# A change to a kernel

A Trainium2 kernel in Tile for eight cores. Each change is traced through the code before it is run; then its result is given, and at the end why.

## The inputs

From the reference program:

~~~python
kernel_name = 'mk_macaron_d1_jaxref_r8_17dc33'
~~~

The reference program's inputs, by name, type and shape, before any split over the cores:

~~~text
L0_attn_x: bfloat16 [8, 512, 128]
L0_attn_W_attn: bfloat16 [384, 128]
L0_attn_W_proj: bfloat16 [128, 128]
L0_attn_lora_attn_A: bfloat16 [128, 64]
L0_attn_lora_attn_B: bfloat16 [64, 384]
L0_attn_lora_proj_A: bfloat16 [128, 64]
L0_attn_lora_proj_B: bfloat16 [64, 128]
L0_attn_bn_gamma: bfloat16 [384]
L0_attn_bn_beta: bfloat16 [384]
L0_ffn_gate_w: bfloat16 [32, 128]
L0_ffn_gate_up_w: bfloat16 [32, 128, 128]
L0_ffn_down_w: bfloat16 [32, 128, 64]
~~~

## The kernel

This version passes the check below.

~~~python
import concourse.bass as bass
import concourse.tile as tile
from concourse import mybir
from concourse.masks import make_identity
F32 = mybir.dt.float32
BF16 = mybir.dt.bfloat16
ALU = mybir.AluOpType
ACT = mybir.ActivationFunctionType
AX = mybir.AxisListType
PSUM = bass.MemoryType.PSUM
EPS = 1e-5
NEG = -1.0e30
P = 128
def input_shard_spec():
    eight = ("core_a", "core_b", "hbm")
    return {"L0_attn_x": (eight, None, None),
            "L0_ffn_gate_up_w": (None, eight, None),
            "L0_ffn_down_w": (None, None, eight)}
def kernel(tc, ins, outs):
    nc = tc.nc
    x_in = ins["L0_attn_x"]
    out = outs[0]
    groups = [list(range(8))]
    from contextlib import ExitStack
    from types import SimpleNamespace
    with ExitStack() as st:
        cst = st.enter_context(tc.sbuf_pool(name="cst", bufs=1))
        wk = st.enter_context(tc.sbuf_pool(name="wk", bufs=1))
        rot = st.enter_context(tc.sbuf_pool(name="rot", bufs=8))
        pg = st.enter_context(tc.tile_pool(name="pg", bufs=2, space=PSUM))
        pu = st.enter_context(tc.tile_pool(name="pu", bufs=3, space=PSUM))
        py = st.enter_context(tc.tile_pool(name="py", bufs=1, space=PSUM))
        pm = st.enter_context(tc.tile_pool(name="pm", bufs=2, space=PSUM))
        x_sb = cst.tile([P, 2, 2, 128], BF16, name="x_sb")
        nc.sync.dma_start(out=x_sb[:].rearrange("p h i c -> p h (i c)"),
                          in_=x_in[0].rearrange("(h p i) c -> p h (i c)", h=2, i=2))
        wgu = cst.tile([P, 2, 2, 128], BF16, name="wgu")
        gu_d = ins["L0_ffn_gate_up_w"]
        for t in range(2):
            nc.sync.dma_start(out=wgu[:, t].rearrange("p b h -> p (b h)"),
                              in_=gu_d[:, t * 8:(t + 1) * 8, :].rearrange("e (k b) h -> e k (b h)", k=4))
        gate_sb = cst.tile([32, 128], BF16, name="gate_sb")
        nc.sync.dma_start(out=gate_sb[:], in_=ins["L0_ffn_gate_w"][:, :])
        dwn = cst.tile([P, 32, 8], BF16, name="dwn")
        with nc.allow_non_contiguous_dma("short rows"):
            nc.sync.dma_start(out=dwn[:], in_=ins["L0_ffn_down_w"].rearrange("e h d -> h e d"))
        wat = cst.tile([P, 3, 128], BF16, name="wat")
        la = cst.tile([P, 64], BF16, name="la")
        lb = cst.tile([64, 384], BF16, name="lb")
        wpr = cst.tile([P, 128], BF16, name="wpr")
        pa = cst.tile([P, 64], BF16, name="pa")
        pb = cst.tile([64, 128], BF16, name="pb")
        gam = cst.tile([P, 3], BF16, name="gam")
        bet = cst.tile([P, 3], BF16, name="bet")
        def load_attn():
            nc.sync.dma_start(out=wat[:], in_=ins["L0_attn_W_attn"].rearrange("(i j) c -> i j c", j=3))
            nc.sync.dma_start(out=la[:], in_=ins["L0_attn_lora_attn_A"][:, :])
            nc.sync.dma_start(out=lb[:], in_=ins["L0_attn_lora_attn_B"][:, :])
            nc.sync.dma_start(out=wpr[:], in_=ins["L0_attn_W_proj"][:, :])
            nc.sync.dma_start(out=pa[:], in_=ins["L0_attn_lora_proj_A"][:, :])
            nc.sync.dma_start(out=pb[:], in_=ins["L0_attn_lora_proj_B"][:, :])
            with nc.allow_non_contiguous_dma("gamma/beta"):
                nc.sync.dma_start(out=gam[:], in_=ins["L0_attn_bn_gamma"].rearrange("(g p) -> p g", p=P))
                nc.sync.dma_start(out=bet[:], in_=ins["L0_attn_bn_beta"].rearrange("(g p) -> p g", p=P))
        nc.scalar.preload_act_table_set("natural_log_exp_and_others")
        ident = cst.tile([P, 128], BF16, name="ident")
        make_identity(nc, ident[:])
        cmat = cst.tile([P, 128], BF16, name="cmat")
        nc.gpsimd.tensor_scalar_add(cmat[:], ident[:], -1.0 / 128)
        epsb = cst.tile([P, 1], F32, name="epsb")
        nc.gpsimd.memset(epsb[:], EPS)
        mhalf = cst.tile([P, 4], F32, name="mhalf")
        nc.gpsimd.memset(mhalf[:], -0.5)
        identf = cst.tile([P, 128], F32, name="identf")
        msk = cst.tile([P, 2, 2, 128], BF16, name="msk")
        def late_consts():
            nc.gpsimd.tensor_copy(identf[:], ident[:])
            nc.gpsimd.memset(msk[:], 0.0)
            for i in range(2):
                for k in range(2):
                    nc.gpsimd.affine_select(out=msk[:, i, k, :], in_=msk[:, i, k, :], pattern=[[-1, 128]],
                                            compare_op=ALU.is_ge, fill=NEG, base=(0 if k <= i else -1),
                                            channel_multiplier=1)
        wT = [cst.tile([P, 8, 2, 128], BF16, name=f"wT{t}") for t in range(2)]
        dT = cst.tile([P, 8, 2, 128], BF16, name="dT")
        myw = [cst.tile([P, 2, 128], BF16, name=f"myw{t}") for t in range(2)]
        myd = cst.tile([P, 2, 128], BF16, name="myd")
        def prep_w(t, copy):
            ps = (pg, pu)[t].tile([P, 2, 128], BF16, tag="gu"[t], name=f"wt{t}")
            for b in range(2):
                nc.tensor.transpose(ps[:, b, :], wgu[:, t, b, :], ident[:])
            copy(myw[t][:], ps[:])
        pd = pg.tile([P, 2, 128], BF16, tag="g")
        def prep_d_pe():
            dwv = dwn[:].rearrange("h e (k b) -> h b (e k)", k=4)
            for b in range(2):
                nc.tensor.transpose(pd[:, b, :], dwv[:, b, :], ident[:])
        def share(cc, sem, dst, src):
            return cc.remote_dma_broadcast_einops(
                dst[:].rearrange("p r b h -> p r (b h)"), src[:].rearrange("p b h -> p (b h)"),
                remote_sem=sem, repeat="R p f -> S p R f")
        def ln_stats(src, n, nm):
            st6 = wk.tile([P, n, 6], F32, name="st6" + nm)
            mv = wk.tile([P, n, 2], F32, name="mv" + nm)
            for i in range(n):
                nc.vector.bn_stats(out=st6[:, i, :], in_=src[i])
            for i in range(n):
                nc.vector.bn_aggr(out=mv[:, i, :], in_=st6[:, i, :])
            return mv
        def ln_rstd(mv, n, nm, on_act):
            rs = wk.tile([P, n], F32, name="rs" + nm)
            nmr = wk.tile([P, n], F32, name="nmr" + nm)
            if on_act:
                lv = wk.tile([P, n], F32, name="lv" + nm)
                nc.scalar.activation(lv[:], mv[:, :, 1], ACT.Ln, bias=epsb[:])
                nc.scalar.activation(rs[:], lv[:], ACT.Exp, scale=-0.5)
            else:
                ve = wk.tile([P, n], F32, name="ve" + nm)
                nc.vector.tensor_scalar_add(ve[:], mv[:, :, 1], EPS)
                nc.gpsimd.tensor_tensor(rs[:], ve[:], mhalf[:, :n], op=ALU.pow)
            if on_act:
                ln_nmr(mv, rs, nmr)
            return rs, nmr
        def ln_nmr(mv, rs, nmr):
            nc.vector.scalar_tensor_tensor(nmr[:], mv[:, :, 0], -1.0, rs[:], op0=ALU.mult, op1=ALU.mult)
        def ln_apply(src, mv, rs, nmr, o, zT, nm, engs=("dve", "act")):
            z = wk.tile([P, 2, 128], BF16, name="z" + nm)
            def norm():
                for i in range(2):
                    k = o + i
                    if engs[i] == "act":
                        nc.scalar.activation(z[:, i, :], src[k], ACT.Identity, bias=nmr[:, k:k + 1],
                                             scale=rs[:, k:k + 1])
                    else:
                        eng = nc.vector if engs[i] == "dve" else nc.gpsimd
                        eng.tensor_scalar(z[:, i, :], src[k], mv[:, k, 0:1], rs[:, k:k + 1],
                                          op0=ALU.subtract, op1=ALU.mult)
            def flip(copy=nc.vector.tensor_copy):
                pz = pm.tile([P, 2, 128], BF16, tag="m")
                for i in range(2):
                    nc.tensor.transpose(pz[:, i, :], z[:, i, :], ident[:])
                copy(zT, pz[:].rearrange("p i t -> p (i t)"))
            return norm, flip
        gateT = cst.tile([P, 32], BF16, name="gateT")
        gateC = cst.tile([P, 2, 32], BF16, name="gateC")
        def router(n, nm, zTs, gT, use_exp, rs=None):
            r = {}
            def logits():
                r["pl"] = pl = pm.tile([P, n, 32], F32, tag="m", name="pl" + nm)
                for i in range(n):
                    for k, g in enumerate(gT):
                        nc.tensor.matmul(pl[:, i, :], zTs[i // 2][:, (i % 2) * 128:(i % 2 + 1) * 128], g,
                                         start=(k == 0), stop=(k == len(gT) - 1))
            def top8():
                pl = r["pl"]
                r["m8"] = m8 = wk.tile([P, n, 8], F32, name="m8" + nm)
                r["rep"] = wk.tile([P, n, 32], F32, name="rep" + nm)
                r["lg"] = lg = wk.tile([P, n, 32], F32, name="lg" + nm)
                r["wbs"] = [None] * (n // 2)
                for i in range(n):
                    nc.vector.max(out=m8[:, i, :], in_=pl[:, i, :])
                if rs is not None:
                    for i in range(n):
                        nc.vector.tensor_scalar(lg[:, i, :], pl[:, i, :], m8[:, i, 0:1], rs[:, i:i + 1],
                                                op0=ALU.subtract, op1=ALU.mult)
                else:
                    nc.vector.tensor_tensor(lg[:], pl[:], m8[:, :, 0:1].to_broadcast([P, n, 32]), op=ALU.subtract)
            def match():
                for i in range(n):
                    nc.vector.match_replace(out=r["rep"][:, i, :], in_to_replace=r["m8"][:, i, :],
                                            in_values=r["pl"][:, i, :], imm_value=NEG)
            def act():
                r["ex"] = ex = wk.tile([P, n, 32], F32, name="ex" + nm)
                if use_exp:
                    r["ins"] = nc.scalar.activation(ex[:], r["lg"][:], ACT.Exp)
                else:
                    r["th"] = th = wk.tile([P, n, 32], F32, name="th" + nm)
                    r["ins"] = nc.scalar.activation(th[:], r["lg"][:], ACT.Tanh, scale=0.5)
            def weights1():
                if not use_exp:
                    th, ex = r["th"], r["ex"]
                    dn = wk.tile([P, n, 32], F32, name="dn" + nm)
                    nc.gpsimd.tensor_scalar(dn[:], th[:], -1.0, 1.0, op0=ALU.mult, op1=ALU.add)
                    nc.vector.reciprocal(dn[:], dn[:])
                    nc.vector.scalar_tensor_tensor(ex[:], th[:], 1.0, dn[:], op0=ALU.add, op1=ALU.mult)
            def mask():
                ex = r["ex"]
                nc.vector.scalar_tensor_tensor(ex[:], r["rep"][:], 0.1 * NEG, ex[:], op0=ALU.is_lt, op1=ALU.mult)
            def total():
                r["sm"] = sm = wk.tile([P, n], F32, name="sm" + nm)
                nc.vector.tensor_reduce(out=sm[:], in_=r["ex"][:], axis=AX.X, op=ALU.add)
            def inverse():
                nc.vector.reciprocal(r["sm"][:], r["sm"][:])
            def expand(hh):
                r["cbx"] = cbx = wk.tile([P, 2, 32, 4], BF16, name=f"cbx{nm}{hh}")
                for i in range(2):
                    nc.vector.tensor_scalar(cbx[:, i], r["ex"][:, 2 * hh + i].unsqueeze(2).to_broadcast([P, 32, 4]),
                                            r["sm"][:, 2 * hh + i:2 * hh + i + 1], None, op0=ALU.mult)
            def spread(hh):
                pw = pm.tile([P, 2, 128], BF16, tag="m", name=f"pw{nm}{hh}")
                for i in range(2):
                    nc.tensor.transpose(pw[:, i, :], r["cbx"][:, i].rearrange("p e k -> p (e k)"), ident[:])
                wbc = wk.tile([P, 256], BF16, name=f"wbc{nm}{hh}")
                nc.vector.tensor_copy(wbc[:], pw[:].rearrange("p i t -> p (i t)"))
                r["wbs"][hh] = wbc
            return SimpleNamespace(r=r, logits=logits, top8=top8, match=match, act=act, weights1=weights1, mask=mask,
                                   total=total, inverse=inverse, expand=expand, spread=spread)
        def ffn_front(jj, zT, act_u):
            g = pg.tile([P, 2, 256], F32, tag="g")
            u = pu.tile([P, 2, 256], F32, tag="u")
            for b in range(2):
                nc.tensor.matmul(g[:, b, :], wT[jj % 2][:, jj // 2, b, :], zT, start=True, stop=True)
            for b in range(2):
                nc.tensor.matmul(u[:, b, :], wT[jj % 2][:, 4 + jj // 2, b, :], zT, start=True, stop=True)
            s = rot.tile([P, 2, 256], BF16, tag="s")
            last = nc.scalar.activation(s[:], g[:], ACT.Silu)
            t = rot.tile([P, 2, 256], BF16, tag="t")
            if act_u:
                ub = rot.tile([P, 2, 256], BF16, tag="ub")
                nc.scalar.copy(ub[:], u[:])
                nc.vector.tensor_tensor(t[:], s[:], ub[:], op=ALU.mult)
            else:
                nc.vector.tensor_tensor(t[:], s[:], u[:], op=ALU.mult)
            return t, last
        def ffn_h(t, wbc, pool_h):
            h = rot.tile([P, 2, 256], BF16, tag="h")
            eng = nc.gpsimd if pool_h else nc.vector
            eng.tensor_tensor(h[:], t[:], wbc[:].unsqueeze(1).to_broadcast([P, 2, 256]), op=ALU.mult)
            return h
        def ffn_y(jj, h, y, first):
            for b in range(2):
                for i in range(2):
                    nc.tensor.matmul(y[:, i, :], h[:, b, i * 128:(i + 1) * 128], dT[:, jj, b, :],
                                     start=(first and jj == 0 and b == 0 and i == 0),
                                     stop=(jj == 7 and b == 1), skip_group_check=True)
        LAG_H = 1
        ORDERED = {mybir.EngineType.PE, mybir.EngineType.DVE, mybir.EngineType.Activation}
        ALL4 = ORDERED | {mybir.EngineType.Pool}
        def ffn_stream(zTs, wbs, y, started, hooks, pool_h, act_u, lag, h_from=(1, 1)):
            ts, hs = [], {}
            last = None
            for n in range(20):
                if n < 16:
                    t, last = ffn_front(n % 8, zTs[n // 8], n in act_u)
                    ts.append(t)
                due = [m for m in range(16) if max(m + LAG_H, h_from[m // 8]) == n]
                for m in due:
                    if m not in pool_h:
                        hs[m] = ffn_h(ts[m], wbs()[m // 8], False)
                for f in hooks.get(n, ()):
                    f()
                for m in due:
                    if m in pool_h:
                        hs[m] = ffn_h(ts[m], wbs()[m // 8], True)
                for m in range(16):
                    if m + lag[m] == n:
                        ffn_y(m % 8, hs[m], y[m // 8], not started and m < 8)
            return last
        x_t = [x_sb[:, 0, 0, :], x_sb[:, 0, 1, :], x_sb[:, 1, 0, :], x_sb[:, 1, 1, :]]
        xT = wk.tile([P, 512], BF16, name="xT")
        zTa = [wk.tile([P, 256], BF16, name=f"zTa{h}") for h in range(2)]
        y1 = py.tile([P, 2, 2, 128], F32, tag="y", name="y1")
        ys = [y1[:, h] for h in range(2)]
        warm = pg.tile([P, 128], F32, tag="g", name="warm")
        def busy(n, w=None, cols=128):
            for _ in range(n):
                if w is None:
                    nc.tensor.matmul(warm[:], ident[:], ident[:], start=True, stop=True)
                else:
                    nc.tensor.matmul(w[:, :cols], ident[:], xT[:, :cols], start=True, stop=True)
        order = tc.manual_schedule(engines=ALL4)
        order.__enter__()
        st6 = wk.tile([P, 4, 6], F32, name="st6a")
        mv = wk.tile([P, 4, 2], F32, name="mva")
        busy(3)
        px = pm.tile([P, 4, 128], BF16, tag="m")
        for i in range(4):
            nc.tensor.transpose(px[:, i, :], x_t[i], ident[:])
        prep_w(0, nc.scalar.copy)
        prep_w(1, nc.scalar.copy)
        nc.scalar.copy(xT[:], px[:].rearrange("p i t -> p (i t)"))
        for i in range(4):
            nc.vector.bn_stats(out=st6[:, i, :], in_=x_t[i])
        ps = pm.tile([P, 32], BF16, tag="m")
        nc.tensor.transpose(ps[:], gate_sb[:], ident[:32, :32])
        nc.vector.tensor_copy(gateT[:], ps[:])
        busy(4)
        pc = pu.tile([P, 32], F32, tag="u")
        nc.tensor.matmul(pc[:], cmat[:], gateT[:], start=True, stop=True)
        for i in range(4):
            nc.vector.bn_aggr(out=mv[:, i, :], in_=st6[:, i, :])
        nc.vector.tensor_copy(gateC[:, 0, :], pc[:])
        nc.vector.tensor_tensor(gateC[:, 1, :], pc[:], gateC[:, 0, :], op=ALU.subtract)
        rs, nmr = ln_rstd(mv, 4, "a", True)
        r1 = router(4, "a", [xT[:, 0:256], xT[:, 256:512]], [gateC[:, 0, :], gateC[:, 1, :]], True, rs)
        an0, af0 = ln_apply(x_t, mv, rs, nmr, 0, zTa[0][:], "a0")
        an1, af1 = ln_apply(x_t, mv, rs, nmr, 2, zTa[1][:], "a1", ("pool", "pool"))
        an0()
        busy(5)
        r1.logits()
        r1.top8()
        busy(6)
        prep_d_pe()
        af0(nc.scalar.copy)
        nc.vector.tensor_scalar_mul(myd[:], pd[:], 0.5)
        r1.match()
        with tc.collective(replica_groups=groups, shared_outs=[wT[0][:], wT[1][:], dT[:]], sems=3) as cc:
            sems = cc.sems
            incs = [share(cc, sems[t], wT[t], myw[t]) for t in range(2)]
            an1()
            incs.append(share(cc, sems[2], dT, myd))
            trigger = cc.last_trigger
            cc.wait_inc(sems[0], incs[0], acquire=[wT[0][:]])
            late_consts()
            cc.wait_inc(sems[1], incs[1], acquire=[wT[1][:]])
            cc.wait_inc(sems[2], incs[2], acquire=[dT[:]])
        with tc.issue_after(trigger.ins):
            load_attn()
        r1.act()
        ld0 = nc.scalar.preload_act_table_set("silu_and_others")
        nc.tensor.matmul(y1[:].rearrange("p h i c -> p (h i c)"), ident[:],
                         x_sb[:].rearrange("p h i c -> p (h i c)"),
                         start=True, stop=False, skip_group_check=True)
        busy(5)
        af1()
        r1.mask()
        r1.total()
        r1.inverse()
        r1.expand(0)
        wmT = cst.tile([P, 128, 3], BF16, name="wmT")
        wcT = cst.tile([P, 128], BF16, name="wcT")
        wmTf = wmT[:].rearrange("p i j -> p (i j)")
        lpT = cst.tile([64, 2, 128], BF16, name="lpT")
        wmpT = cst.tile([P, 128], BF16, name="wmpT")
        def prep_a0():
            ps = pm.tile([64, 2, 128], BF16, tag="m")
            nc.tensor.transpose(ps[:, 0, :], la[:], ident[:])
            nc.tensor.transpose(ps[:, 1, :], pa[:], ident[:])
            nc.scalar.copy(lpT[:], ps[:])
        def prep_a1():
            ps = pm.tile([P, 3, 128], F32, tag="m")
            for j in range(3):
                nc.tensor.matmul(ps[:, j, :], wat[:, j, :], ident[:], start=True, stop=False)
                nc.tensor.matmul(ps[:, j, :], lb[:, j * 128:(j + 1) * 128], lpT[:, 0, :], start=False, stop=True)
            nc.scalar.copy(wmT[:].rearrange("p i j -> p j i"), ps[:])
        def prep_p1():
            ps = pm.tile([P, 128], F32, tag="m")
            nc.tensor.matmul(ps[:], wpr[:], ident[:], start=True, stop=False)
            nc.tensor.matmul(ps[:], pb[:], lpT[:, 1, :], start=False, stop=True)
            nc.scalar.copy(wmpT[:], ps[:])
        def prep_p2():
            ps = pm.tile([P, 128], F32, tag="m")
            nc.tensor.matmul(ps[:], wpr[:], wmpT[:], start=True, stop=True)
            nc.scalar.copy(wcT[:], ps[:])
        gqk = cst.tile([P, 2], F32, name="gqk")
        gbv = cst.tile([P, 2], F32, name="gbv")
        vp = [wk.tile([P, 2, 130], BF16, name=f"vp{h}") for h in range(2)]
        def prep_bn():
            nc.gpsimd.tensor_tensor(gqk[:, 0:1], gam[:, 0:1], gam[:, 1:2], op=ALU.mult)
            nc.gpsimd.tensor_tensor(gqk[:, 1:2], bet[:, 0:1], gam[:, 1:2], op=ALU.mult)
            nc.gpsimd.tensor_scalar_mul(gqk[:], gqk[:], float(128 ** -0.5))
            nc.gpsimd.tensor_copy(gbv[:, 0:1], gam[:, 2:3])
            nc.gpsimd.tensor_copy(gbv[:, 1:2], bet[:, 2:3])
            for h in range(2):
                nc.gpsimd.memset(vp[h][:, :, 128:129], 1.0)
        xq = wk.tile([P, 512], F32, name="xq")
        xkv = wk.tile([P, 2, 512], BF16, name="xkv")
        bst = wk.tile([P, 3, 2, 6], F32, name="bst")
        zTb = [wk.tile([P, 256], BF16, name=f"zTb{h}") for h in range(2)]
        def project(h, c):
            pool, tag = (((pm, "m"), (pu, "u"), (pu, "u")), ((pg, "g"), (pg, "g"), (pm, "m")))[h][c]
            ps = pool.tile([P, 256], F32, tag=tag, name=f"qkv{h}{c}")
            nc.tensor.matmul(ps[:], wmTf[:, c * 128:(c + 1) * 128], zTb[h][:], start=True, stop=True)
            return ps
        def evacuate(h, c, ps):
            if c == 0:
                nc.scalar.copy(xq[:, h * 256:(h + 1) * 256], ps[:])
            else:
                nc.scalar.copy(xkv[:, c - 1, h * 256:(h + 1) * 256], ps[:])
        def count(h, c, ps):
            nc.vector.bn_stats(out=bst[:, c, h, :], in_=ps[:])
        srcs = [[ys[h][:, i, :] for i in range(2)] for h in range(2)]
        ra = {}
        def ln2a_stats():
            ra["mv"] = ln_stats(srcs[0], 2, "b0")
            ra["rs"] = ln_rstd(ra["mv"], 2, "b0", False)
        def ln2a_norm():
            ln_nmr(ra["mv"], *ra["rs"])
            n, ra["flip"] = ln_apply(srcs[0], ra["mv"], *ra["rs"], 0, zTb[0][:], "b0")
            n()
        LAG1 = (5, 5, 5, 5, 5, 4, 3, 3, 5, 5, 4, 4, 4, 5, 4, 3)
        ffn_stream([zTa[0][:], zTa[1][:]], lambda: r1.r["wbs"], ys, True, {
            0: [lambda: r1.spread(0)], 1: [lambda: r1.expand(1)], 2: [lambda: r1.spread(1)],
            4: [prep_a0],
            5: [prep_a1],
            7: [prep_bn],
            16: [lambda: nc.scalar.preload_act_table_set("natural_log_exp_and_others"), ln2a_stats],
        }, (0, 1, 2, 5, 7, 9, 11, 13, 14), (7, 9, 10, 11, 13), LAG1)
        w1 = pg.tile([P, 512], F32, tag="g", name="w1")
        prep_p1()
        busy(1, w1, 512)
        prep_p2()
        mvb = ln_stats(srcs[1], 2, "b1")
        rsb, nmrb = ln_rstd(mvb, 2, "b1", True)
        ln2a_norm()
        nb, fb = ln_apply(srcs[1], mvb, rsb, nmrb, 0, zTb[1][:], "b1")
        nb()
        busy(5, w1, 512)
        ra["flip"](nc.scalar.copy)
        fb()
        pa_ = [project(0, c) for c in range(3)]
        pb_ = [project(1, c) for c in range(2)]
        for c in range(3):
            count(0, c, pa_[c])
            evacuate(0, c, pa_[c])
        pb_.append(project(1, 2))
        for c in range(3):
            count(1, c, pb_[c])
            evacuate(1, c, pb_[c])
        w2 = pu.tile([P, 512], F32, tag="u", name="w2")
        busy(16, w2, 512)
        every = wk.tile([P, 8, 3, 12], F32, name="every")
        with tc.collective(replica_groups=groups, shared_outs=[every[:]], sems=1) as cc:
            (recv,) = cc.sems
            inc = cc.remote_dma_broadcast_einops(
                every[:].rearrange("p r c s -> p r (c s)"), bst[:].rearrange("p c h s -> p (c h s)"),
                remote_sem=recv, repeat="R p f -> S p R f")
            cc.wait_inc(recv, inc, acquire=[every[:]])
        x1 = [wk.tile([P, 2, 128], F32, name=f"x1{h}") for h in range(2)]
        for h in range(2):
            nc.scalar.copy(x1[h][:], ys[h][:])
        gs = wk.tile([P, 3, 2], F32, name="gs")
        for c in range(3):
            nc.vector.bn_aggr(out=gs[:, c, :], in_=every[:, :, c, :])
        mneg = wk.tile([P, 1], F32, name="mneg")
        nc.vector.tensor_scalar_mul(mneg[:], gs[:, 0, 0:1], -1.0)
        var = wk.tile([P, 3], F32, name="var")
        rstd = wk.tile([P, 3], F32, name="rstd")
        nc.scalar.activation(var[:], gs[:, :, 1], ACT.Ln, bias=epsb[:])
        nc.scalar.activation(rstd[:], var[:], ACT.Exp, scale=-0.5)
        qa = wk.tile([P, 1], F32, name="qa")
        nc.vector.scalar_tensor_tensor(qa[:], rstd[:, 0:1], rstd[:, 1:2], gqk[:, 0:1], op0=ALU.mult, op1=ALU.mult)
        qt = wk.tile([P, 1], F32, name="qt")
        nc.vector.tensor_tensor(qt[:], rstd[:, 1:2], gqk[:, 1:2], op=ALU.mult)
        qb = wk.tile([P, 1], F32, name="qb")
        nc.vector.scalar_tensor_tensor(qb[:], mneg[:], qa[:], qt[:], op0=ALU.mult, op1=ALU.add)
        qe = [wk.tile([P, 256], BF16, name=f"qe{h}") for h in range(2)]
        nc.vector.tensor_scalar(qe[0][:], xq[:, 0:256], qa[:], qb[:], op0=ALU.mult, op1=ALU.add)
        nc.scalar.activation(qe[1][:], xq[:, 256:512], ACT.Identity, bias=qb[:], scale=qa[:])
        av = wk.tile([P, 1], F32, name="av")
        nc.gpsimd.tensor_tensor(av[:], rstd[:, 2:3], gbv[:, 0:1], op=ALU.mult)
        wca = wk.tile([P, 128], BF16, name="wca")
        nc.gpsimd.tensor_scalar(wca[:], wcT[:], av[:], None, op0=ALU.mult)
        bv = wk.tile([P, 1], F32, name="bv")
        nc.gpsimd.tensor_scalar(bv[:], gs[:, 2, 0:1], av[:], gbv[:, 1:2], op0=ALU.mult, op1=ALU.subtract)
        bvb = wk.tile([P, 128], BF16, name="bvb")
        nc.gpsimd.tensor_scalar(bvb[:], bv[:].to_broadcast([P, 128]), -1.0, None, op0=ALU.mult)
        x2 = [wk.tile([P, 2, 128], F32, name=f"x2{h}") for h in range(2)]
        at = [{} for _ in range(4)]
        spool = ((pg, "g"), (pg, "g"), (pu, "u"), (pu, "u"))
        def a_scores(k):
            h, i = k // 2, k % 2
            n = 256 * (h + 1)
            pool, tag = spool[k]
            at[k]["ss"] = ss = pool.tile([P, 512], F32, tag=tag, name=f"ss{k}")
            nc.tensor.matmul(ss[:, :n], qe[h][:, i * 128:(i + 1) * 128], xkv[:, 0, :n], start=True, stop=False)
            nc.tensor.matmul(ss[:, n - 256:n], ident[:], msk[:, i].rearrange("p k t -> p (k t)"),
                             start=False, stop=True)
        def a_max(k):
            n = 256 * (k // 2 + 1)
            at[k]["nm"] = nm = wk.tile([P, 1], F32, name=f"nm{k}")
            nc.vector.tensor_reduce(out=nm[:], in_=at[k]["ss"][:, :n], axis=AX.X, op=ALU.max, negate=True)
        def a_exp(k):
            n = 256 * (k // 2 + 1)
            at[k]["p"] = p = wk.tile([P, 512], BF16, name=f"p{k}")
            nc.scalar.activation(p[:, :n], at[k]["ss"][:, :n], ACT.Exp, bias=at[k]["nm"][:])
        def a_flip(k):
            n = 256 * (k // 2 + 1)
            pool, tag = spool[k]
            at[k]["pp"] = pp = pool.tile([P, 512], BF16, tag=tag, name=f"pp{k}")
            for b in range(n // 128):
                nc.tensor.transpose(pp[:, b * 128:(b + 1) * 128], at[k]["p"][:, b * 128:(b + 1) * 128], ident[:])
        def a_copy(k, copy):
            n = 256 * (k // 2 + 1)
            at[k]["pT"] = pT = wk.tile([P, 512], BF16, name=f"pT{k}")
            copy(pT[:, :n], at[k]["pp"][:, :n])
        def a_out(k):
            n = 256 * (k // 2 + 1)
            at[k]["po"] = po = pm.tile([P, 130], F32, tag="m", name=f"po{k}")
            for b in range(n // 128):
                nc.tensor.matmul(po[:, :129], at[k]["pT"][:, b * 128:(b + 1) * 128], vp[b // 2][:, b % 2, :129],
                                 start=(b == 0), stop=(b == n // 128 - 1))
        def a_norm(k):
            po = at[k]["po"]
            ri = wk.tile([P, 1], F32, name=f"ri{k}")
            nc.vector.reciprocal(ri[:], po[:, 128:129])
            nc.vector.scalar_tensor_tensor(x2[k // 2][:, k % 2, :], po[:, 0:128], ri[:], x1[k // 2][:, k % 2, :],
                                           op0=ALU.mult, op1=ALU.add)
        vcopy = nc.vector.tensor_copy
        zTc = [wk.tile([P, 256], BF16, name=f"zTc{h}") for h in range(2)]
        src2 = [[x2[h][:, i, :] for i in range(2)] for h in range(2)]
        w3 = py.tile([P, 512], F32, tag="y", name="w3")
        a_scores(0)
        a_scores(1)
        a_max(0)
        a_max(1)
        pv = pm.tile([P, 4, 128], F32, tag="m")
        for i in range(4):
            nc.tensor.matmul(pv[:, i, :], xkv[:, 1, i * 128:(i + 1) * 128], wca[:], start=True, stop=False)
            nc.tensor.matmul(pv[:, i, :], bvb[:], wcT[:], start=False, stop=True)
        a_exp(0)
        a_scores(2)
        a_max(2)
        a_exp(1)
        busy(2, w3, 256)
        a_flip(0)
        a_copy(0, vcopy)
        nc.scalar.copy(vp[0][:, :, 0:128], pv[:, 0:2, :])
        a_flip(1)
        a_scores(3)
        a_copy(1, vcopy)
        nc.scalar.copy(vp[1][:, :, 0:128], pv[:, 2:4, :])
        a_exp(2)
        a_out(0)
        a_out(1)
        a_norm(0)
        a_norm(1)
        mvc = ln_stats(src2[0], 2, "c0")
        rsc = wk.tile([P, 2], F32, name="rsc0")
        lvc = wk.tile([P, 2], F32, name="lvc0")
        nc.scalar.activation(lvc[:], mvc[:, :, 1], ACT.Ln, bias=epsb[:])
        nc.scalar.activation(rsc[:], lvc[:], ACT.Exp, scale=-0.5)
        a_max(3)
        a_exp(3)
        a_flip(2)
        busy(8, w3, 512)
        nf, ff = ln_apply(src2[0], mvc, rsc, None, 0, zTc[0][:], "c0", ("dve", "dve"))
        nf()
        a_copy(2, vcopy)
        ff()
        a_flip(3)
        c0 = router(2, "c0", [zTc[0][:]], [gateT[:]], True)
        c0.logits()
        a_copy(3, vcopy)
        a_out(2)
        c0.top8()
        c0.match()
        c0.act()
        nc.scalar.preload_act_table_set("silu_and_others")
        a_norm(2)
        c0.mask()
        a_out(3)
        c0.total()
        c0.inverse()
        c0.expand(0)
        a_norm(3)
        rb = {}
        def ln3b_stats():
            rb["mv"] = ln_stats(src2[1], 2, "c1")
            rb["rs"] = ln_rstd(rb["mv"], 2, "c1", False)
        def ln3b_norm():
            n, rb["flip"] = ln_apply(src2[1], rb["mv"], *rb["rs"], 0, zTc[1][:], "c1", ("dve", "dve"))
            n()
        wb2 = [None, None]
        def c0_last():
            c0.spread(0)
            wb2[0] = c0.r["wbs"][0]
        res = [wk.tile([P, 256], BF16, name=f"res{h}") for h in range(2)]
        allr = [wk.tile([P, 8, 256], BF16, name=f"allr{h}") for h in range(2)]
        c1 = router(2, "c1", [zTc[1][:]], [gateT[:]], False)
        def c1_last():
            c1.spread(0)
            wb2[1] = c1.r["wbs"][0]
        y2t = py.tile([P, 2, 2, 128], F32, tag="y", name="y2")
        y2 = [y2t[:, h] for h in range(2)]
        def result(h):
            nc.vector.tensor_tensor(res[h][:], x2[h][:].rearrange("p i c -> p (i c)"),
                                    y2[h][:].rearrange("p i c -> p (i c)"), op=ALU.add)
            return cc.remote_dma_broadcast_einops(allr[h][:], res[h][:], remote_sem=cc.sems[h],
                                                  repeat="R p f -> S p R f")
        def store(h, inc):
            cc.wait_inc(cc.sems[h], inc, acquire=[allr[h][:]])
            nc.sync.dma_start(
                out=out.rearrange("r (h p i) c -> h p r (i c)", h=2, i=2)[h], in_=allr[h][:])
        incs2 = []
        LAG2 = (5, 5, 5, 5, 5, 5, 4, 4, 5, 5, 5, 5, 4, 5, 3, 3)
        with tc.collective(replica_groups=groups, shared_outs=[allr[0][:], allr[1][:]], sems=2) as cc:
          ffn_stream([zTc[0][:], zTc[1][:]], lambda: wb2, y2, False, {
            0: [ln3b_stats],
            1: [c0_last],
            2: [ln3b_norm],
            4: [lambda: rb["flip"](nc.scalar.copy)],
            5: [c1.logits, c1.top8, c1.act, c1.match],
            6: [c1.weights1],
            7: [c1.mask, c1.total, c1.inverse, lambda: c1.expand(0)],
            9: [c1_last],
            12: [lambda: incs2.append(result(0))],
          }, (2, 4, 7, 8, 9, 11, 13), (1, 3, 4, 5, 6, 7, 9, 10, 12, 13, 15), LAG2, (2, 10))
          store(0, incs2[0])
          incs2.append(result(1))
          store(1, incs2[1])
        order.__exit__(None, None, None)
~~~

## The check

Each version is built for the chip and then run in the instruction-level simulator with its race detector on. The run must end, and the outputs must be finite and agree with the reference within bounds. A version can fail by a data race, a semaphore race, a deadlock, NaN or inf, wrong values, a read of memory that it has not written, or a refusal by the build. The simulator fills memory that was never written with NaN and refuses most reads of bytes that still belong to an earlier tile. Tile gives a tile its slot at its first write; tiles of one tag take their slots in the order in which the code first writes them, while other ready work may be reordered; a deadlock over slots is found when the kernel is built.

## Change 1, to the kernel above

~~~diff
--- before.py
+++ after.py
@@ -28,8 +28,8 @@
         wk = st.enter_context(tc.sbuf_pool(name="wk", bufs=1))
         rot = st.enter_context(tc.sbuf_pool(name="rot", bufs=8))
         pg = st.enter_context(tc.tile_pool(name="pg", bufs=2, space=PSUM))
-        pu = st.enter_context(tc.tile_pool(name="pu", bufs=3, space=PSUM))
-        py = st.enter_context(tc.tile_pool(name="py", bufs=1, space=PSUM))
+        pu = st.enter_context(tc.tile_pool(name="pu", bufs=2, space=PSUM))
+        py = st.enter_context(tc.tile_pool(name="py", bufs=2, space=PSUM))
         pm = st.enter_context(tc.tile_pool(name="pm", bufs=2, space=PSUM))
         x_sb = cst.tile([P, 2, 2, 128], BF16, name="x_sb")
         nc.sync.dma_start(out=x_sb[:].rearrange("p h i c -> p h (i c)"),
@@ -213,15 +213,16 @@
             for b in range(2):
                 nc.tensor.matmul(u[:, b, :], wT[jj % 2][:, 4 + jj // 2, b, :], zT, start=True, stop=True)
             s = rot.tile([P, 2, 256], BF16, tag="s")
-            last = nc.scalar.activation(s[:], g[:], ACT.Silu)
-            t = rot.tile([P, 2, 256], BF16, tag="t")
+            nc.scalar.activation(s[:], g[:], ACT.Silu)
             if act_u:
                 ub = rot.tile([P, 2, 256], BF16, tag="ub")
                 nc.scalar.copy(ub[:], u[:])
-                nc.vector.tensor_tensor(t[:], s[:], ub[:], op=ALU.mult)
-            else:
-                nc.vector.tensor_tensor(t[:], s[:], u[:], op=ALU.mult)
-            return t, last
+                u = ub
+            return s, u
+        def ffn_t(s, u):
+            t = rot.tile([P, 2, 256], BF16, tag="t")
+            nc.vector.tensor_tensor(t[:], s[:], u[:], op=ALU.mult)
+            return t
         def ffn_h(t, wbc, pool_h):
             h = rot.tile([P, 2, 256], BF16, tag="h")
             eng = nc.gpsimd if pool_h else nc.vector
@@ -236,13 +237,15 @@
         LAG_H = 1
         ORDERED = {mybir.EngineType.PE, mybir.EngineType.DVE, mybir.EngineType.Activation}
         ALL4 = ORDERED | {mybir.EngineType.Pool}
-        def ffn_stream(zTs, wbs, y, started, hooks, pool_h, act_u, lag, h_from=(1, 1)):
-            ts, hs = [], {}
-            last = None
-            for n in range(20):
-                if n < 16:
-                    t, last = ffn_front(n % 8, zTs[n // 8], n in act_u)
-                    ts.append(t)
+        def ffn_stream(zTs, wbs, y, started, hooks, pool_h, act_u, lag, h_from=(1, 1), mid={}):
+            fs, ts, hs = [], [], {}
+            for n in range(-1, 20):
+                if n < 15:
+                    fs.append(ffn_front((n + 1) % 8, zTs[(n + 1) // 8], n + 1 in act_u))
+                for f in mid.get(n, ()):
+                    f()
+                if 0 <= n < 16:
+                    ts.append(ffn_t(*fs[n]))
                 due = [m for m in range(16) if max(m + LAG_H, h_from[m // 8]) == n]
                 for m in due:
                     if m not in pool_h:
@@ -254,13 +257,11 @@
                         hs[m] = ffn_h(ts[m], wbs()[m // 8], True)
                 for m in range(16):
                     if m + lag[m] == n:
-                        ffn_y(m % 8, hs[m], y[m // 8], not started and m < 8)
-            return last
+                        ffn_y(m % 8, hs[m], y[m // 8], started)
         x_t = [x_sb[:, 0, 0, :], x_sb[:, 0, 1, :], x_sb[:, 1, 0, :], x_sb[:, 1, 1, :]]
         xT = wk.tile([P, 512], BF16, name="xT")
         zTa = [wk.tile([P, 256], BF16, name=f"zTa{h}") for h in range(2)]
-        y1 = py.tile([P, 2, 2, 128], F32, tag="y", name="y1")
-        ys = [y1[:, h] for h in range(2)]
+        ys = [py.tile([P, 2, 128], F32, tag="y", name=f"y1{h}") for h in range(2)]
         warm = pg.tile([P, 128], F32, tag="g", name="warm")
         def busy(n, w=None, cols=128):
             for _ in range(n):
@@ -318,9 +319,10 @@
             load_attn()
         r1.act()
         ld0 = nc.scalar.preload_act_table_set("silu_and_others")
-        nc.tensor.matmul(y1[:].rearrange("p h i c -> p (h i c)"), ident[:],
-                         x_sb[:].rearrange("p h i c -> p (h i c)"),
-                         start=True, stop=False, skip_group_check=True)
+        for h in range(2):
+            nc.tensor.matmul(ys[h][:].rearrange("p i c -> p (i c)"), ident[:],
+                             x_sb[:, h].rearrange("p i c -> p (i c)"),
+                             start=True, stop=False, skip_group_check=True)
         busy(5)
         af1()
         r1.mask()
@@ -390,22 +392,21 @@
             n()
         LAG1 = (5, 5, 5, 5, 5, 4, 3, 3, 5, 5, 4, 4, 4, 5, 4, 3)
         ffn_stream([zTa[0][:], zTa[1][:]], lambda: r1.r["wbs"], ys, True, {
-            0: [lambda: r1.spread(0)], 1: [lambda: r1.expand(1)], 2: [lambda: r1.spread(1)],
-            4: [prep_a0],
-            5: [prep_a1],
+            0: [lambda: r1.spread(0)], 2: [lambda: r1.expand(1)], 3: [lambda: r1.spread(1)],
             7: [prep_bn],
             16: [lambda: nc.scalar.preload_act_table_set("natural_log_exp_and_others"), ln2a_stats],
         }, (0, 1, 2, 5, 7, 9, 11, 13, 14), (7, 9, 10, 11, 13), LAG1)
         w1 = pg.tile([P, 512], F32, tag="g", name="w1")
+        prep_a0()
+        prep_a1()
         prep_p1()
-        busy(1, w1, 512)
-        prep_p2()
         mvb = ln_stats(srcs[1], 2, "b1")
         rsb, nmrb = ln_rstd(mvb, 2, "b1", True)
         ln2a_norm()
         nb, fb = ln_apply(srcs[1], mvb, rsb, nmrb, 0, zTb[1][:], "b1")
         nb()
-        busy(5, w1, 512)
+        prep_p2()
+        busy(4, w1, 512)
         ra["flip"](nc.scalar.copy)
         fb()
         pa_ = [project(0, c) for c in range(3)]
@@ -571,8 +572,7 @@
         def c1_last():
             c1.spread(0)
             wb2[1] = c1.r["wbs"][0]
-        y2t = py.tile([P, 2, 2, 128], F32, tag="y", name="y2")
-        y2 = [y2t[:, h] for h in range(2)]
+        y2 = [py.tile([P, 2, 128], F32, tag="y", name=f"y2{h}") for h in range(2)]
         def result(h):
             nc.vector.tensor_tensor(res[h][:], x2[h][:].rearrange("p i c -> p (i c)"),
                                     y2[h][:].rearrange("p i c -> p (i c)"), op=ALU.add)
~~~

### Trace

1. The diff, hunk by hunk.
- Pools: `pu` goes from 3 to 2 bufs, `py` from 1 to 2; PSUM tags "u" and "y".
- `ffn_front` returns `s, u` (or `ub`); the new `ffn_t` does the multiply into tag "t".
- `ffn_stream` runs `range(-1, 20)`, with fronts one trip ahead and a `mid` argument; `last` is gone.
- The `ffn_y` call passes `started` in place of `not started and m < 8`.
- `y1` becomes two tiles `y10`, `y11`, one bank each; the residual matmul becomes one per half.
- Hooks: `expand(1)` and `spread(1)` one trip later; `prep_a0` and `prep_a1` move after the stream; `prep_p2` moves and `busy` counts change.
- `y2` becomes two tiles of tag "y".

2. Bank count: `pg` 2 + `pu` 2 + `py` 2 + `pm` 2 = 8, exactly the eight 2 KiB banks that the Trainium skill's PSUM page gives. A y half is 2 x 128 x 4 = 1024 bytes and fits in one bank. The space closes.

3. Can tag "u" deadlock with 2 slots? Trip -1 writes u0. Trip 0 writes u1, then `ffn_t(*fs[0])` reads u0. Trip 1 writes u2 into u0's slot, whose last reader was issued in trip 0. Trip 14 writes u15 after u13 has been copied to `ub` in trip 12; trip 15 has no front and consumes fs[15]. Where `act_u` holds, the copy to `ub` frees u earlier. No wait points forward here.

4. Other users of "u". `wt1` and `pc` precede the stream and are read before it. `project(0,1)` and `project(0,2)` take both slots; their `count` and `evacuate` precede `w2`. Then `ss2`, `ss3`, `pp2`, `pp3`: `pp2` needs `ss2` released, and `a_exp(2)` is issued before `a_flip(2)`; `pp3` needs `ss3`, and `a_exp(3)` is also earlier. The second stream's front 0 needs `pp2` read, which `a_copy(2, vcopy)` does beforehand. No cycle.

5. Rotating tiles: "s", "ub", "t", "h" have 8 buffers. The s lead is one trip. The largest lag is 5, so h of trip m+1 is consumed by trip m+5, four or so ahead. Eight slots cover it.

6. Moved reads. `spread(1)` at trip 3 writes `wbs[1]`; the first user is m=8 at trip 9. `prep_a0` writes `lpT` before `prep_a1` and `prep_p1` read it; `wmT` is written before `project`. `prep_p1` writes `wmpT` before `prep_p2` reads it, and `wcT` is read only later. In stream two, front 8 runs at trip 7 and reads `zTc[1]`, which the flip hook writes at trip 4. `c0_last` at trip 1 precedes h_from 2. `w1` is now first written by `busy(4, w1, 512)`, a plain start=True target. All these are written first.

7. Flag of `ffn_y`. The function itself lies between two hunks and is unchanged: `start=(first and jj == 0 and b == 0 and i == 0)`. Its fourth argument is now `started`. Stream one passes `True` for `started`, stream two passes `False`. Does this invert the meaning?

8. Stream one, by hand. Before it, `nc.tensor.matmul(ys[h]..., ident[:], x_sb[:, h]..., start=True, stop=False)` puts x into both halves. At trip 5, m=0 with lag 5: jj=0, b=0, i=0 gives start = True. By the Trainium skill's PSUM page a first_mm matmul clears the bits of the whole bank in the quadrants written, then overwrites its own columns. So columns 0-127 of `y10` lose x. The next matmul, i=1, has start False but finds its bits clear, and overwrites columns 128-255, losing x there too. b=1 and jj 1 to 7 then add. At m=8 (lag 5, trip 13), jj is 0 again and `y11` loses x the same way. In the earlier version first was `not True and ...`, False throughout, so x survived.

9. Is x added anywhere else afterwards? `nc.scalar.copy(x1[h][:], ys[h][:])` takes only the bank contents, and `ln2a_stats` and `ln_stats(srcs[1], ...)` read the same tiles. No other line restores the residual. The FFN output alone goes to attention: finite, since every column was written, but different.

10. Stream two, by hand. `started` is False, so no matmul into `y20` or `y21` has start. The two slots of tag "y" held `y10`/`y11` and then `w3`; `w3`'s `busy` matmuls and the y1 matmuls set the bits of columns 0-255 and nothing clears them. The first y2 matmul at trip 5 therefore adds onto old numbers. One slot holds `w3` data (columns of `xT` through the identity), the other the old y1 half. The sums are finite but wrong. Could this be refused as a read of an earlier tile's data? The accumulate is made inside PSUM by a TensorE write, and the printed lines do not settle how the simulator classes that; the Trainium skill does not say. Following written bits, it yields finite sums.

11. Remaining sync: y halves sit in different banks, so `ln2a_stats` at trip 16 reads `y10`, finished at trip 10 (m=7, lag 3), while PE writes `y11`. `result(0)` at trip 12 likewise reads only `y20`, whose last write, m=7 with lag 4, is at trip 11. Semaphore lines are untouched.

12. Weighing. The certain fault on every schedule is the inverted start flag: the residual x is erased in stream one, and y2 begins on stale sums in stream two. Neither produces NaN by itself. Slots, banks and moved reads close. A refusal of the stale accumulation in stream two is the lesser possibility. The run is expected to end with finite outputs that disagree with the reference.

Verdict before the run: it gives wrong values (chance of passing: 3 in 100).

### Result

The version read memory that it had not written, or went out of bounds.

~~~text
concourse.bass_interp.WorkerFailure: Worker process crashed during simulation: 1 (exit code 1), 2 (exit code 1), 3 (exit code 1), 4 (exit code 1), 5 (exit code 1), 6 (exit code 1), 7 (exit code 1), 8 (exit code 1)
Worker 1 raised RuntimeError: Attempt to read data for psum tensor y20_895 (id: 77) accessed memory that's potentially conflicting with
- y11_159 (line 264, id: 3)
(The other workers' errors are in this exception's `raised`, and on stderr.)
~~~

## Trying a fix

Steps 7 and 10 found this: `y20_895` (id 77) is opened by an `ffn_y` matmul without `start`, which adds onto the slot of `y11_159` (line 264, id 3). The fourth argument must be `not started`; that also cures step 8's loss of the residual.

~~~diff
--- before.py
+++ after.py
@@ -258,5 +258,5 @@
                 for m in range(16):
                     if m + lag[m] == n:
-                        ffn_y(m % 8, hs[m], y[m // 8], started)
+                        ffn_y(m % 8, hs[m], y[m // 8], not started)
         x_t = [x_sb[:, 0, 0, :], x_sb[:, 0, 1, :], x_sb[:, 1, 0, :], x_sb[:, 1, 1, :]]
         xT = wk.tile([P, 512], BF16, name="xT")
~~~

With `not started`, stream one has no start and adds to x. In stream two m=0 and m=8 each open their own bank with `start`, so both halves begin afresh, and the i=1 columns find clear bits and overwrite. Dropping `m < 8` is needed, since `y21` has its own bank. No slot or count changes. A second fault hidden in the one-trip lead or the two "u" slots is possible, but those orders recount cleanly, so a pass is likely. Chance of passing: 91 in 100.

The patched version passed the check.

The run confirms that with `not started` the build, the race detector and the comparison all pass, so the two "u" slots and the one-trip lead hid no second fault. The patch cures the fault and gives up no part of the change. The two streams share the one edited line, so the run did not test the lost residual of stream one apart from the refusal; the patched version was not run on a chip.

## Why change 1 failed

The rule is on the Trainium skill's PSUM page: a matmul without the start flag adds where the written bit is set, so it needs the old value, and the check refuses most reads of bytes that belong to an earlier tile. Before the change `not started and m < 8` gave stream two one start, at m=0, which cleared the bits of the single bank of `y2`. By the same page a chip would add the stale sums and give no error (not run).

The trace in hindsight. The inversion was found in steps 7, 8 and 10; the ranking failed. Step 10 left open whether the add counts as a read: "the printed lines do not settle how the simulator classes that". Step 12 then made the refusal "the lesser possibility". But the check says that the simulator "refuses most reads of bytes that still belong to an earlier tile", and step 10 itself had the matmul adding to an earlier tile's numbers. Such a read stops the run before any output is compared, whereas the loss of x in step 8 shows only in that comparison.

Step 10 also did not say which slot `y20` takes. Counting first writes, `y10`, `y11`, `w3`, `y20`, leads to `y11`'s slot. The recounted trips in steps 3, 6 and 11 hold, and the patched version passed with them unchanged.

To carry over. When a change touches the start flag of matmuls into a reused PSUM slot, check for each caller that the first matmul into each new tile starts it, or that the tile is set to zero before it. If neither holds, the written bits are set and the bytes still belong to the earlier tile, expect the simulator to refuse the add (here as a read of the earlier tile), before wrong values can be compared.
